# A change to a kernel

A Trainium2 kernel in raw Bass for eight cores. Each change is traced through the code before it is run; then its result is given, and at the end why.

## The inputs

From the reference program:

~~~python
kernel_name = 'mk_sandwich_d1_jaxref_1024_47e4a7'
def setup_inputs(seed: int = 0):
    np.random.seed(seed)
    _w = jnp.asarray
    def _L0_attn_setup():
        import jax, jax.numpy as jnp
        import numpy as np
        DIM = 1024
        HEADS = 16
        DIM_HEAD = 64
        B, S = (4, 2048)
        key = jax.random.key(seed)
        ks = jax.random.split(key, 6)
        sd = 1.0 / np.sqrt(DIM)
        return {'latents': jax.random.normal(ks[0], (B, S, DIM), dtype=jnp.float32), 'ln_gamma': jnp.ones((DIM,), dtype=jnp.float32), 'ln_beta': jnp.zeros((DIM,), dtype=jnp.float32), 'Wq': jax.random.normal(ks[1], (DIM, HEADS * DIM_HEAD), dtype=jnp.float32) * sd, 'Wk': jax.random.normal(ks[2], (DIM, HEADS * DIM_HEAD), dtype=jnp.float32) * sd, 'Wv': jax.random.normal(ks[3], (DIM, HEADS * DIM_HEAD), dtype=jnp.float32) * sd, 'Wo': jax.random.normal(ks[4], (HEADS * DIM_HEAD, DIM), dtype=jnp.float32) * sd}
    _L0_attn_in = _L0_attn_setup()
    def _L0_ffn_setup():
        import jax, jax.numpy as jnp
        import numpy as np
        DIM = 1024
        def _reference_tuple_inner(x, W_r, W_k, W_v, mu_r, mu_k):
            B, T, C = x.shape
            x_prev = jnp.concatenate([jnp.zeros((B, 1, C), x.dtype), x[:, :-1, :]], axis=1)
            xr = mu_r * x + (1.0 - mu_r) * x_prev
            xk = mu_k * x + (1.0 - mu_k) * x_prev
            r = jax.nn.sigmoid(jnp.einsum('btc,dc->btd', xr, W_r))
            k = jnp.einsum('btc,dc->btd', xk, W_k)
            k_act = jnp.square(jax.nn.relu(k))
            out = r * jnp.einsum('btc,dc->btd', k_act, W_v)
            new_state = x[:, -1, :]
            return (out, new_state)
        key = jax.random.key(seed)
        ks = jax.random.split(key, 6)
        B, T, C = (8, 2048, DIM)
        x = jax.random.normal(ks[0], (B, T, C), dtype=jnp.float32)
        s = 1.0 / np.sqrt(C)
        W_r = jax.random.uniform(ks[1], (C, C), jnp.float32, -s, s)
        W_k = jax.random.uniform(ks[2], (C, C), jnp.float32, -s, s)
        W_v = jax.random.uniform(ks[3], (C, C), jnp.float32, -s, s)
        mu_r = jax.random.uniform(ks[4], (C,), jnp.float32)
        mu_k = jax.random.uniform(ks[5], (C,), jnp.float32)
        return {'x': x, 'W_r': W_r, 'W_k': W_k, 'W_v': W_v, 'mu_r': mu_r, 'mu_k': mu_k}
    _L0_ffn_in = _L0_ffn_setup()
    _d = {
        "L0_attn_latents": _L0_attn_in["latents"],
        "L0_attn_ln_gamma": _L0_attn_in["ln_gamma"],
        "L0_attn_ln_beta": _L0_attn_in["ln_beta"],
        "L0_attn_Wq": _L0_attn_in["Wq"],
        "L0_attn_Wk": _L0_attn_in["Wk"],
        "L0_attn_Wv": _L0_attn_in["Wv"],
        "L0_attn_Wo": _L0_attn_in["Wo"],
        "L0_ffn_W_r": _L0_ffn_in["W_r"],
        "L0_ffn_W_k": _L0_ffn_in["W_k"],
        "L0_ffn_W_v": _L0_ffn_in["W_v"],
        "L0_ffn_mu_r": _L0_ffn_in["mu_r"],
        "L0_ffn_mu_k": _L0_ffn_in["mu_k"],
    }
    _x0 = _d["L0_attn_latents"]
    _d["L0_attn_latents"] = jax.random.normal(jax.random.fold_in(jax.random.key(seed), 1), (8, 4096, 1024), dtype=_x0.dtype)
    del _x0
    return _d
~~~

## The kernel

This version passes the check below. Parts that the changes do not touch are left out, as marked.

~~~python
import itertools
import numpy as np
from contextlib import ExitStack
import concourse.bass as bass
import concourse.mybir as mybir
from concourse.bass_utils import run_bass_kernel_spmd
F32 = mybir.dt.float32
BF16 = mybir.dt.bfloat16
AF = mybir.ActivationFunctionType
ALU = mybir.AluOpType
AX = mybir.AxisListType
EPS = 1e-5
LN8 = float(np.log(8.0))
def build_nc(S=4096, D=1024, H=16, dh=64):
    CT = D // 128
    NT = S // 128
    QC = S // 512
    KT = S // 128
    NP = H // 2
    EC = D // 512
    NPAIR = QC * NP
    NK = NP * KT
    VW = 2 * (dh + 1)
    nc = bass.Bass("TRN2", target_bir_lowering=False)
    x_h = nc.dram_tensor("x", [S, D], F32, kind="ExternalInput").ap()
    w_h = {n: nc.dram_tensor(n, [D, D], F32, kind="ExternalInput").ap()
           for n in ("wq", "wk", "wv", "wo", "wrt", "wkt", "wvt")}
    gam_h = nc.dram_tensor("gamma", [128, CT], F32, kind="ExternalInput").ap()
    bet_h = nc.dram_tensor("beta", [128, CT], F32, kind="ExternalInput").ap()
    mur_h = nc.dram_tensor("mur", [128, CT], F32, kind="ExternalInput").ap()
    muk_h = nc.dram_tensor("muk", [128, CT], F32, kind="ExternalInput").ap()
    out_h = nc.dram_tensor("out", [S, D], F32, kind="ExternalOutput").ap()
    qt_h = nc.dram_tensor("qt_h", [NP * 128, S], BF16, kind="Internal").ap()
    kt_h = nc.dram_tensor("kt_h", [NP * 128, S], BF16, kind="Internal").ap()
    v_h = nc.dram_tensor("v_h", [NP, 128, KT * VW], BF16, kind="Internal").ap()
    wb_h = {n: nc.dram_tensor(n + "_b", [D, D], BF16, kind="Internal").ap()
            for n in ("wo", "wrt", "wkt", "wvt")}
    x1_h = nc.dram_tensor("x1_h", [S, D], F32, kind="Internal").ap()
    with ExitStack() as top:
        E = top.enter_context
        def sem(name):
            return E(nc.semaphore(name))
        def sems(name, n):
            return [E(nc.semaphore(name + str(i))) for i in range(n)]
        d_const = sem("d_const")
        d_x = sems("d_x", 4)
        d_win = {n: sem("d_" + n) for n in ("wk", "wq", "wv")}
        d_wb = sem("d_wb")
        d_kqs = sems("d_kqs", NP)
        d_vs = sems("d_vs", 2)
        d_kv = sems("d_kv", 2)
        d_w = sems("d_w", 2)
        d_xr = sems("d_xr", 3)
        d_x1s = sems("d_x1s", 3)
        d_x1c = sems("d_x1c", 2)
        d_out = sems("d_out", 2)
        s_ident = sem("s_ident")
        s_stat = sem("s_stat")
# ... lines 59 to 72 left out
        s_root = sem("s_root")
        s_spread = sem("s_spread")
        s_bias_mm = sem("s_bias_mm")
        s_bias = sem("s_bias")
        s_sct = sem("s_sct")
        s_exp = sem("s_exp")
        s_av = sem("s_av")
        s_oev = sem("s_oev")
        s_at = sem("s_at")
        s_bgmm = sems("s_bgmm", 2)
        s_bgfree = sems("s_bgfree", 2)
        s_var1 = sem("s_var1")
        s_rs1 = sem("s_rs1")
        s_x1 = sem("s_x1")
        s_var2 = sem("s_var2")
        s_rs2 = sem("s_rs2")
        s_xn = sem("s_xn")
# ... lines 90 to 95 left out
        P = E(ExitStack()).enter_context
        ident_sb = P(nc.sbuf_tensor("ident_sb", [128, 128], BF16))
        onesb_sb = P(nc.sbuf_tensor("onesb_sb", [128, 1], BF16))
        onesf_sb = P(nc.sbuf_tensor("onesf_sb", [128, 128], F32))
        bias_sb = P(nc.sbuf_tensor("bias_sb", [128, NP], F32))
        mur_sb = P(nc.sbuf_tensor("mur_sb", [128, CT], F32))
        muk_sb = P(nc.sbuf_tensor("muk_sb", [128, CT], F32))
        ceps_sb = P(nc.sbuf_tensor("ceps_sb", [128, 1], F32))
        ceps2_sb = P(nc.sbuf_tensor("ceps2_sb", [128, 1], F32))
        ceps4_sb = P(nc.sbuf_tensor("ceps4_sb", [128, 1], F32))
        cln8_sb = P(nc.sbuf_tensor("cln8_sb", [128, 1], F32))
        st_sb = [P(nc.sbuf_tensor(f"st{i}", [128, 12], F32)) for i in range(2)]
        mv_sb = [P(nc.sbuf_tensor(f"mv{i}", [128, 2], F32)) for i in range(2)]
        rs_sb = [P(nc.sbuf_tensor(f"rs{i}", [128, 1], F32)) for i in range(2)]
        mv1_sb = [P(nc.sbuf_tensor(f"mv1_{i}", [128, 2], F32)) for i in range(2)]
        rs1_sb = [P(nc.sbuf_tensor(f"rs1_{i}", [128, 1], F32)) for i in range(2)]
        mv2_sb = [P(nc.sbuf_tensor(f"mv2_{i}", [128, 2], F32)) for i in range(2)]
        rs2_sb = [P(nc.sbuf_tensor(f"rs2_{i}", [128, 1], F32)) for i in range(2)]
        mv3_sb = [P(nc.sbuf_tensor(f"mv3_{i}", [128, 2], F32)) for i in range(2)]
        rs3_sb = [P(nc.sbuf_tensor(f"rs3_{i}", [128, 1], F32)) for i in range(2)]
        kT_sb = P(nc.sbuf_tensor("kT_sb", [128, 2 * S], BF16))
        v_sb = P(nc.sbuf_tensor("v_sb", [128, 2 * KT * VW], BF16))
        q_sb = P(nc.sbuf_tensor("q_sb", [128, 2 * 512], BF16))
        exp_sb = P(nc.sbuf_tensor("exp_sb", [128, 3 * 1024], BF16))
        stage_sb = [P(nc.sbuf_tensor(f"stage{i}", [128, 512], F32)) for i in range(2)]
        bc_sb = [P(nc.sbuf_tensor(f"bc{i}", [64, 512], F32)) for i in range(2)]
        at_sb = P(nc.sbuf_tensor("at_sb", [128, 2 * NP * 512], BF16))
        start = ExitStack()
        A = start.enter_context
        identf_sb = A(nc.sbuf_tensor("identf_sb", [128, 128], BF16))
        gam_sb = A(nc.sbuf_tensor("gam_sb", [128, CT], F32))
        bet_sb = A(nc.sbuf_tensor("bet_sb", [128, CT], F32))
        betb_sb = A(nc.sbuf_tensor("betb_sb", [128, CT], BF16))
        betr_sb = A(nc.sbuf_tensor("betr_sb", [128, CT * 128], BF16))
        bqk_sb = A(nc.sbuf_tensor("bqk_sb", [128, 2 * NP], F32))
        bvb_sb = A(nc.sbuf_tensor("bvb_sb", [128, D], F32))
        w_sb = {n: A(nc.sbuf_tensor(n + "_sb", [128, CT * D], BF16)) for n in ("wk", "wq", "wv")}
        x_sb = A(nc.sbuf_tensor("x_sb", [128, 4 * D], F32))
        xa_sb = A(nc.sbuf_tensor("xa_sb", [128, 4 * D], BF16))
        xT_sb = A(nc.sbuf_tensor("xT_sb", [128, 2 * CT * 512], BF16))
        kq_sb = A(nc.sbuf_tensor("kq_sb", [128, NP * 512], BF16))
        sq_sb = A(nc.sbuf_tensor("sq_sb", [128, NP * 512], BF16))
        vst_sb = A(nc.sbuf_tensor("vst_sb", [128, 2 * NP * 4 * VW], BF16))
        nmax_sb = A(nc.sbuf_tensor("nmax_sb", [128, 4 * QC], F32))
        nall_sb = A(nc.sbuf_tensor("nall_sb", [128, 4], F32))
        prod_sb = A(nc.sbuf_tensor("prod_sb", [128, 2], F32))
        root_sb = A(nc.sbuf_tensor("root_sb", [128, 2], F32))
        spread_sb = A(nc.sbuf_tensor("spread_sb", [128, NP], F32))
        ps_pj = A(nc.psum_tensor("ps_pj", [128, 2048], F32))
        ps_t = [A(nc.psum_tensor(f"ps_t{i}", [128, 1024], BF16)) for i in range(2)]
        ps_f = A(nc.psum_tensor("ps_f", [128, 512], F32))
        ps_n = A(nc.psum_tensor("ps_n", [128, 512], F32))
        start.close()
        wr_sb = P(nc.sbuf_tensor("wr_sb", [128, 2 * CT * D], BF16))
        xnT_sb = P(nc.sbuf_tensor("xnT_sb", [128, CT * 514], BF16))
        xrT_sb = P(nc.sbuf_tensor("xrT_sb", [128, CT * 512], BF16))
        xkT_sb = P(nc.sbuf_tensor("xkT_sb", [128, CT * 512], BF16))
        dm_sb = P(nc.sbuf_tensor("dm_sb", [128, 2 * 512], BF16))
        kact_sb = P(nc.sbuf_tensor("kact_sb", [128, CT * 512], BF16))
        k1_sb = P(nc.sbuf_tensor("k1_sb", [128, 2 * 512], BF16))
        rt_sb = P(nc.sbuf_tensor("rt_sb", [128, 4 * D], BF16))
        orow_sb = P(nc.sbuf_tensor("orow_sb", [128, 2 * D], F32))
        grow_sb = P(nc.sbuf_tensor("grow_sb", [128, 2 * D], F32))
        x1_sb = P(nc.sbuf_tensor("x1_sb", [128, 3 * D], F32))
        x1c_sb = P(nc.sbuf_tensor("x1c_sb", [128, 2 * D], F32))
        xn_sb = P(nc.sbuf_tensor("xn_sb", [128, 4 * D], BF16))
        ps_sc = P(nc.psum_tensor("ps_sc", [128, 2048], F32))
        alias = ExitStack()
        ps_tb = [alias.enter_context(nc.psum_tensor(f"ps_tb{i}", [128, 1024], BF16)) for i in range(2)]
        alias.close()
        ps_bg = [P(nc.psum_tensor(f"ps_bg{i}", [128, 512], F32)) for i in range(2)]
        ps_o = [P(nc.psum_tensor(f"ps_o{i}", [128, 512], F32)) for i in range(2)]
        def landed(n, ring, size=16):
            return size * (n // ring + 1)
        def exp_n(idx, kt):
            return idx * KT + kt + 1
        UNITS = 3 * NP
        NUNIT = QC * UNITS
        def group_at(qc, p):
            ch = qc - 1
            if p < 8:
                return "o", ch, p
            if p < 12:
                return ("v", ch - 1, p - 8) if ch >= 1 else None
            if p < 16:
                return "t", ch, p - 12
            if p < 20:
                return ("v", ch - 1, p - 12) if ch >= 1 else None
            if p < 28:
                return "r", ch, p - 20
            if p < 36:
                return "k", ch, p - 28
            return "v", ch, p - 36
        def period(qc):
            return 44 if qc == QC else 36
        number = {}
        for qc in range(1, QC + 1):
            for p in range(period(qc)):
                if group_at(qc, p):
                    number[group_at(qc, p)] = len(number)
        K0 = 14
        def quota(k):
            return max(0, k - K0) * 36 * 8 // (NK - K0)
        kend = {}
        for k in range(NK):
            for m in range(quota(k), quota(k + 1)):
                if m % 8 == 7:
                    kend[m // 8] = k
        ends_at = {k: [p for p in kend if kend[p] == k] for k in range(NK)}
        def bg_done(e, kind, ch, g):
            n = number[kind, ch, g]
            e.wait_ge(s_bgmm[n % 2], n // 2 + 1)
        def sync_prog(e):
            for i in range(NT):
                if i >= 4:
                    e.wait_ge(s_xa, i - 3)
                e.dma_start(out=x_sb[:, i % 4 * D:(i % 4 + 1) * D],
                            in_=x_h[i * 128:(i + 1) * 128, :]).then_inc(d_x[i % 4], 16)
            def kv_load(idx):
                qc, pj, sl = idx // NP, idx % NP, idx % 2
                if idx >= 2:
                    e.wait_ge(s_av, 2 * (idx - 1))
                e.dma_start(out=q_sb[:, sl * 512:(sl + 1) * 512],
                            in_=qt_h[pj * 128:(pj + 1) * 128, qc * 512:(qc + 1) * 512]).then_inc(d_kv[sl], 16)
                e.dma_start(out=kT_sb[:, sl * S:(sl + 1) * S],
                            in_=kt_h[pj * 128:(pj + 1) * 128, :]).then_inc(d_kv[sl], 16)
                e.dma_start(out=v_sb[:, sl * KT * VW:(sl + 1) * KT * VW], in_=v_h[pj]).then_inc(d_kv[sl], 16)
            def w_load(name, slot):
                e.dma_start(out=wr_sb[:, slot * CT * D:(slot + 1) * CT * D].rearrange("p (c d) -> p c d", d=D),
                            in_=wb_h[name].rearrange("(c p) d -> p c d", p=128)).then_inc(d_w[slot], 16)
            def x_load(t):
                if t >= 3:
                    e.wait_ge(d_x1s[t % 3], landed(t - 3, 3))
                    e.wait_ge(s_xn, t - 2)
                e.dma_start(out=x1_sb[:, t % 3 * D:(t % 3 + 1) * D],
                            in_=x_h[t * 128:(t + 1) * 128, :]).then_inc(d_xr[t % 3], 16)
            def x1c_load(t):
                e.wait_ge(d_x1s[t % 3], landed(t, 3))
                if t >= 2:
                    e.wait_ge(s_out, t - 1)
                e.dma_start(out=x1c_sb[:, t % 2 * D:(t % 2 + 1) * D],
                            in_=x1_h[t * 128:(t + 1) * 128, :]).then_inc(d_x1c[t % 2], 16)
# ... lines 238 to 241 left out
            kv_load(0)
            for idx in range(NPAIR):
                qc, pj = idx // NP, idx % NP
                ch = qc - 1
                if idx + 1 < NPAIR:
                    kv_load(idx + 1)
                if pj == 0 and ch >= 1:
                    bg_done(e, "k", ch - 1, 7)
                    w_load("wvt", 1)
                if pj == 0 and ch >= 0:
                    for it in range(3):
                        x_load(4 * ch + it)
# ... lines 254 to 321 left out
            def x1_store(t):
                e.wait_ge(s_x1, t + 1)
                e.dma_start(out=x1_h[t * 128:(t + 1) * 128, :],
                            in_=x1_sb[:, t % 3 * D:(t % 3 + 1) * D]).then_inc(d_x1s[t % 3], 16)
            def out_store(t):
                e.wait_ge(s_out, t + 1)
                e.dma_start(out=out_h[t * 128:(t + 1) * 128, :],
                            in_=grow_sb[:, t % 2 * D:(t % 2 + 1) * D]).then_inc(d_out[t % 2], 16)
            def stores(qc, p):
                ch = qc - 1
                if p in (2, 4, 6, 8):
                    x1_store(4 * ch + (p - 2) // 2)
                if p in (10, 12, 18, 20) and ch >= 1:
                    out_store(4 * (ch - 1) + (10, 12, 18, 20).index(p))
                if p in (38, 40, 42):
                    out_store(4 * ch + (p - 38) // 2)
# ... lines 338 to 345 left out
        def vector_prog(e):
# ... lines 347 to 358 left out
            def stats(src, off, mv, done):
                st = st_sb[next(turn) % 2]
                for half in range(EC):
                    e.bn_stats(st[:, half * 6:half * 6 + 6], src[:, off + half * 512:off + (half + 1) * 512])
                e.drain()
                e.bn_aggr(mv[:], st[:, 0:6 * EC]).then_inc(done, 1)
            def x_stats(t):
                e.wait_ge(d_x[t % 4], landed(t, 4))
                stats(x_sb, t % 4 * D, mv_sb[t % 2], s_stat)
            def x_apply(t):
                e.wait_ge(s_rstd, t + 1)
                if t >= 4:
                    e.wait_ge(s_tr, t - 3)
                o = t % 4 * D
                e.tensor_scalar(xa_sb[:, o:o + D], x_sb[:, o:o + D], mv_sb[t % 2][:, 0:1], rs_sb[t % 2][:],
                                ALU.subtract, ALU.mult).then_inc(s_xa, 1)
            def take_tile(t):
                e.wait_ge(s_tr, t + 1)
                xo = t // 4 % 2 * CT * 512
                e.tensor_copy(xT_sb[:, xo:xo + CT * 512].rearrange("p (c s) -> p c s", s=512)
                              [:, :, t % 4 * 128:(t % 4 + 1) * 128],
                              ps_t[t % 2][:].rearrange("p (c s) -> p c s", s=128)).then_inc(s_trv, 1)
            def fold(name):
                for c in range(CT):
                    e.tensor_scalar_mul(w_sb[name][:, c * D:(c + 1) * D], w_sb[name][:, c * D:(c + 1) * D],
                                        gam_sb[:, c:c + 1]).then_inc(s_fold, 1)
# ... lines 385 to 397 left out
            for n in range(QC):
                for u in range(UNITS):
# ... lines 400 to 420 left out
                    else:
                        it, ec = o // EC, o % EC
                        if o == 0 and n >= 2:
                            e.wait_ge(d_vs[n % 2], landed(n - 2, 2))
                        vo = n % 2 * NP * 4 * VW
                        e.tensor_tensor(
                            vst_sb[:, vo:vo + NP * 4 * VW].rearrange("p (a t h w) -> p a t h w", a=NP, t=4, h=2)
                            [:, ec * 4:(ec + 1) * 4, it, :, 0:dh],
                            bank.rearrange("p (a h w) -> p a h w", a=4, h=2),
# ... lines 430 to 450 left out
            e.wait_ge(s_root, 1)
            for half in range(2):
                e.tensor_scalar(spread_sb[:, half * 4:(half + 1) * 4], ident_sb[:, 0:128:32],
                                root_sb[:, half:half + 1], -1.0, ALU.mult, ALU.mult).then_inc(s_spread, 1)
            e.wait_ge(s_bias_mm, 1)
            e.tensor_copy(bias_sb[:], ps_f[:, 0:NP]).then_inc(s_bias, 1)
            def pair_out(idx):
                if idx >= 1:
                    e.wait_ge(s_at, 2 * idx)
                e.wait_ge(s_av, 2 * (idx + 1))
                for r2 in range(2):
                    e.tensor_copy(stage_sb[r2][0:65, :], ps_o[r2][0:65, :]).then_inc(s_oev, 1)
                e.drain()
            def pair_rec(r2):
                e.reciprocal(stage_sb[r2][64:65, :], stage_sb[r2][64:65, :])
            def pair_norm(idx):
                ao = (idx // NP % 2 * NP + idx % NP) * 512
                e.drain()
                for r2 in range(2):
                    for h in range(2):
                        e.stream_shuffle(bc_sb[r2][32 * h:32 * h + 32, :], stage_sb[r2][64:96, :], [0] * 32)
                e.drain()
                for r2 in range(2):
                    e.tensor_tensor(at_sb[r2 * 64:(r2 + 1) * 64, ao:ao + 512], stage_sb[r2][0:64, :],
                                    bc_sb[r2][:], ALU.mult).then_inc(s_at, 1)
            def residual1(t):
                oo, xo = t % 2 * D, t % 3 * D
                e.wait_ge(s_rs1, t + 1)
                e.tensor_scalar(orow_sb[:, oo:oo + D], orow_sb[:, oo:oo + D], mv1_sb[t % 2][:, 0:1],
                                rs1_sb[t % 2][:], ALU.subtract, ALU.mult)
                e.drain()
                e.wait_ge(d_xr[t % 3], landed(t, 3))
                e.tensor_tensor(x1_sb[:, xo:xo + D], x1_sb[:, xo:xo + D], orow_sb[:, oo:oo + D],
                                ALU.add).then_inc(s_x1, 1)
                e.drain()
                stats(x1_sb, xo, mv2_sb[t % 2], s_var2)
            def norm2(t):
                xo = t % 3 * D
                e.wait_ge(s_rs2, t + 1)
                e.tensor_scalar(xn_sb[:, t % 4 * D:(t % 4 + 1) * D], x1_sb[:, xo:xo + D], mv2_sb[t % 2][:, 0:1],
                                rs2_sb[t % 2][:], ALU.subtract, ALU.mult).then_inc(s_xn, 1)
            def mixes(ch, c0):
                e.drain()
                for c in range(c0, c0 + 4):
                    a, b = c * 514 + 2, c * 514 + 1
                    dm = dm_sb[:, c % 2 * 512:(c % 2 + 1) * 512]
                    e.tensor_sub(dm, xnT_sb[:, a:a + 512], xnT_sb[:, b:b + 512])
                    e.drain()
                    e.scalar_tensor_tensor(xrT_sb[:, c * 512:(c + 1) * 512], dm, mur_sb[:, c:c + 1],
                                           xnT_sb[:, b:b + 512], ALU.mult, ALU.add)
                    e.scalar_tensor_tensor(xkT_sb[:, c * 512:(c + 1) * 512], dm, muk_sb[:, c:c + 1],
                                           xnT_sb[:, b:b + 512], ALU.mult, ALU.add).then_inc(s_mix, 1)
            def final(t):
                go = t % 2 * D
                e.wait_ge(s_rs3, t + 1)
                e.tensor_scalar(grow_sb[:, go:go + D], grow_sb[:, go:go + D], mv3_sb[t % 2][:, 0:1],
                                rs3_sb[t % 2][:], ALU.subtract, ALU.mult)
                e.drain()
                e.wait_ge(d_x1c[t % 2], landed(t, 2))
                e.tensor_tensor(grow_sb[:, go:go + D], grow_sb[:, go:go + D], x1c_sb[:, go:go + D],
                                ALU.add).then_inc(s_out, 1)
            def take_group(kind, ch, g):
                n = number[kind, ch, g]
                ps, free = ps_bg[n % 2], s_bgfree[n % 2]
                t, ec = 4 * ch + g // 2, g % 2
                if kind == "r":
                    return
                bg_done(e, kind, ch, g)
                if kind == "o":
                    oo = t % 2 * D
                    e.tensor_copy(orow_sb[:, oo + ec * 512:oo + (ec + 1) * 512], ps[:]).then_inc(free, 1)
                    if ec == 1:
                        e.drain()
                        stats(orow_sb, oo, mv1_sb[t % 2], s_var1)
                elif kind == "t":
                    if g == 0:
                        e.drain()
                        seam = xnT_sb[:].rearrange("p (c s) -> p c s", s=514)
                        if ch == 0:
                            e.memset(seam[:, :, 1:2], 0.0)
                        else:
                            e.tensor_copy(seam[:, :, 1:2], seam[:, :, 513:514])
                        e.drain()
                    e.tensor_copy(xnT_sb[:].rearrange("p (c s) -> p c s", s=514)
                                  [:, :, 2 + g * 128:2 + (g + 1) * 128],
                                  ps_tb[n % 2][:].rearrange("p (c s) -> p c s", s=128)).then_inc(free, 1)
                elif kind == "k":
                    k1 = k1_sb[:, g % 2 * 512:(g % 2 + 1) * 512]
                    e.tensor_scalar_max(k1, ps[:], 0.0).then_inc(free, 1)
                    e.drain()
                    e.tensor_mul(kact_sb[:, g * 512:(g + 1) * 512], k1, k1).then_inc(s_kact, 1)
                else:
                    go = t % 2 * D
                    if ec == 0 and t >= 2:
                        e.wait_ge(d_out[t % 2], landed(t - 2, 2))
                    e.scalar_tensor_tensor(grow_sb[:, go + ec * 512:go + (ec + 1) * 512],
                                           rt_sb[:, g * 512:(g + 1) * 512], 1.0, ps[:],
                                           ALU.add, ALU.mult).then_inc(free, 1)
                    if ec == 1:
                        e.drain()
                        stats(grow_sb, go, mv3_sb[t % 2], s_var3)
            def position(qc, p):
                ch = qc - 1
                if group_at(qc, p):
                    take_group(*group_at(qc, p))
                if p in (2, 4, 6, 8):
                    residual1(4 * ch + (p - 2) // 2)
                if p in (3, 5, 7, 9):
                    norm2(4 * ch + (p - 3) // 2)
                if p in (15, 16):
                    mixes(ch, (p - 15) * 4)
                if p in (10, 12, 18, 20) and ch >= 1:
                    final(4 * (ch - 1) + (10, 12, 18, 20).index(p))
                if p in (38, 40, 42):
                    final(4 * ch + (p - 38) // 2)
            for qc in range(QC):
                for k in range(NK):
                    idx = qc * NP + k // KT
                    if k % KT == 0 and idx >= 1:
                        pair_out(idx - 1)
                    if k % KT in (1, 5) and idx >= 1:
                        pair_rec(k % KT // 5)
                    if k % KT == 9 and idx >= 1:
                        pair_norm(idx - 1)
                    for p in ends_at[k]:
                        if qc >= 1:
                            position(qc, p)
            pair_out(NPAIR - 1)
            pair_rec(0)
            pair_rec(1)
            pair_norm(NPAIR - 1)
            for p in range(period(QC)):
                position(QC, p)
            final(NT - 1)
        def scalar_prog(e):
            def rstd_x(t):
                e.wait_ge(s_stat, t + 1)
                if t >= 2:
                    e.wait_ge(s_xa, t - 1)
                e.activation(rs_sb[t % 2][:], mv_sb[t % 2][:, 1:2], AF.Ln, scale=(1.0 + EPS), bias=ceps2_sb[:])
                e.drain()
                e.activation(rs_sb[t % 2][:], rs_sb[t % 2][:], AF.Exp, scale=-0.5).then_inc(s_rstd, 1)
            for t in range(4):
                rstd_x(t)
            for n in range(QC):
                for u in range(UNITS):
                    unit, o = n * UNITS + u, u % NP
                    if u < 2 * NP:
                        e.wait_ge(s_pjv, unit + 1)
                        dst = kt_h if u < NP else qt_h
                        e.dma_start(out=dst[o * 128:(o + 1) * 128, n * 512:(n + 1) * 512],
                                    in_=kq_sb[:, o * 512:(o + 1) * 512]).then_inc(d_kqs[o], 16)
                    if n + 1 < QC and u % 6 == 2:
                        rstd_x(4 * (n + 1) + u // 6)
                e.wait_ge(s_pjv, (n + 1) * UNITS)
                vo = n % 2 * NP * 4 * VW
                e.dma_start(out=v_h.rearrange("a p w -> p a w")[:, :, n * 4 * VW:(n + 1) * 4 * VW],
                            in_=vst_sb[:, vo:vo + NP * 4 * VW].rearrange("p (a w) -> p a w", a=NP)
                            ).then_inc(d_vs[n % 2], 16)
            e.wait_ge(s_prod, 1)
            e.activation(root_sb[:], prod_sb[:], AF.Ln)
            e.drain()
            e.activation(root_sb[:], root_sb[:], AF.Exp, scale=0.5, bias=cln8_sb[:]).then_inc(s_root, 1)
            def rstd(t, mv, rs, eps, ready, done):
                e.wait_ge(ready, t + 1)
                e.activation(rs[t % 2][:], mv[t % 2][:, 1:2], AF.Ln, bias=eps[:])
                e.drain()
                e.activation(rs[t % 2][:], rs[t % 2][:], AF.Exp, scale=-0.5).then_inc(done, 1)
            def tanh(ch, g):
                n = number["r", ch, g]
                bg_done(e, "r", ch, g)
                if g == 0 and ch >= 1:
                    bg_done(e, "v", ch - 1, 7)
                    e.wait_ge(s_var3, 4 * ch)
                e.activation(rt_sb[:, g * 512:(g + 1) * 512], ps_bg[n % 2][:], AF.Tanh,
                             scale=0.5).then_inc(s_bgfree[n % 2], 1)
            def position(qc, p, part):
                ch = qc - 1
                item = group_at(qc, p)
                if part == 1 and item and item[0] == "r":
                    tanh(item[1], item[2])
                if part == 3 and p in (1, 3, 5, 7):
                    rstd(4 * ch + p // 2, mv1_sb, rs1_sb, ceps_sb, s_var1, s_rs1)
                if part == 3 and item and item[0] == "v" and item[2] % 2 == 1:
                    rstd(4 * item[1] + item[2] // 2, mv3_sb, rs3_sb, ceps4_sb, s_var3, s_rs3)
                if part == 5 and p in (2, 4, 6, 8):
                    rstd(4 * ch + (p - 2) // 2, mv2_sb, rs2_sb, ceps_sb, s_var2, s_rs2)
            for qc in range(QC):
                for k in range(NK):
                    kt, idx = k % KT, qc * NP + k // KT
                    e.wait_ge(s_sct, exp_n(idx, kt))
                    if idx == 0 and kt == 0:
                        e.wait_ge(s_bias, 1)
                    if idx >= 1 and kt < 2:
                        e.wait_ge(s_av, 2 * idx - 1 + kt)
                    bp, eo = kt % 2 * 1024, kt % 3 * 1024
                    e.activation(exp_sb[:, eo:eo + 1024], ps_sc[:, bp:bp + 1024], AF.Exp,
                                 bias=bias_sb[:, k // KT:k // KT + 1], scale=0.125).then_inc(s_exp, 1)
                    if qc >= 1:
                        for part in (1, 3, 5):
                            for p in ends_at.get(k - part, []):
                                position(qc, p, part)
            for p in range(period(QC)):
                for part in (1, 3, 5):
                    position(QC, p, part)
        def tensor_prog(e):
            def give_tile(t):
                e.wait_ge(s_xa, t + 1)
                if t >= 2:
                    e.wait_ge(s_trv, t - 1)
                for c in range(CT):
                    xo = t % 4 * D + c * 128
                    mm = e.transpose(ps_t[t % 2][:, c * 128:(c + 1) * 128], xa_sb[:, xo:xo + 128], ident_sb[:])
                mm.then_inc(s_tr, 1)
            def norm_mm(n, grp):
                if n or grp:
                    e.wait_ge(s_nmax, n * 4 + grp)
                for j in range(4):
                    o = (4 * grp + j) % NP
                    e.wait_ge(s_sq, n * 2 * NP + 4 * grp + j + 1)
                    e.matmul(ps_n[32 * j:32 * j + 1, :], onesb_sb[:], sq_sb[:, o * 512:(o + 1) * 512],
                             start=True, stop=True).then_inc(s_nrm, 1)
            e.wait_ge(s_ident, 2)
            e.wait_ge(s_vones, 1)
# ... lines 675 to 677 left out
            for n in range(QC):
                xo = n % 2 * CT * 512
                for u in range(UNITS):
                    unit, o = n * UNITS + u, u % NP
                    name = ("wk", "wq", "wv")[u // NP]
                    if n == 0 and u in (0, NP):
                        e.wait_ge(d_win[name], 16 * CT)
                        for j in range(NP):
                            for c in range(CT):
                                mm = e.matmul(ps_f[:, u + j:u + j + 1],
                                              w_sb[name][:, c * D + j * 128:c * D + (j + 1) * 128],
                                              betb_sb[:, c:c + 1], start=(c == 0), stop=(c == CT - 1))
                        mm.then_inc(s_fold_mm, 1)
                        e.wait_ge(s_fold, (u // NP + 1) * CT)
                    if n == 0 and u == 2 * NP:
                        e.wait_ge(d_win[name], 16 * CT)
                        for ec in range(EC):
                            if ec:
                                e.wait_ge(s_fold, 2 * CT + ec)
                            for c in range(CT):
                                mm = e.matmul(ps_f[:], betr_sb[:, c * 128:(c + 1) * 128],
                                              w_sb[name][:, c * D + ec * 512:c * D + (ec + 1) * 512],
                                              start=(c == 0), stop=(c == CT - 1))
                            mm.then_inc(s_fold_mm, 1)
                        e.wait_ge(s_fold, 3 * CT + EC)
                    if u == 0:
# ... lines 704 to 711 left out
                    for c in range(CT):
                        if u < 2 * NP:
                            mm = e.matmul(bank, w_sb[name][:, c * D + o * 128:c * D + (o + 1) * 128],
                                          xT_sb[:, xo + c * 512:xo + (c + 1) * 512],
                                          start=(c == 0), stop=(c == CT - 1))
                        else:
                            it, ec = o // EC, o % EC
                            mm = e.matmul(bank, xT_sb[:, xo + c * 512 + it * 128:xo + c * 512 + (it + 1) * 128],
                                          w_sb[name][:, c * D + ec * 512:c * D + (ec + 1) * 512],
                                          start=(c == 0), stop=(c == CT - 1))
                    mm.then_inc(s_pj, 1)
            e.wait_ge(s_spread, 2)
            e.matmul(ps_f[:, 0:NP], onesf_sb[:], spread_sb[:], start=True, stop=True).then_inc(s_bias_mm, 1)
            def av(idx, kt):
                sl, eo = idx % 2, kt % 3 * 1024
                e.wait_ge(s_exp, exp_n(idx, kt))
                if kt == 0 and idx >= 1:
                    e.wait_ge(s_oev, 2 * idx)
                for r2 in range(2):
                    vo = sl * KT * VW + kt * VW + r2 * 65
                    mm = e.matmul(ps_o[r2][0:65, :], v_sb[:, vo:vo + 65],
                                  exp_sb[:, eo + r2 * 512:eo + (r2 + 1) * 512],
                                  start=(kt == 0), stop=(kt == KT - 1))
                if kt >= KT - 2:
                    mm.then_inc(s_av, 1)
            def row_mm(kind, ch, g, c):
                n = number[kind, ch, g]
                ps = ps_bg[n % 2]
                if c == 0:
                    if n >= 2:
                        e.wait_ge(s_bgfree[n % 2], n // 2)
                    if kind == "o" and g == 0:
                        e.wait_ge(s_at, 2 * NP * (ch + 1))
                        e.wait_ge(d_w[0], 16 * (2 * ch + 1))
                    if kind == "r" and g == 0:
                        e.wait_ge(s_mix, CT * (ch + 1))
                        e.wait_ge(d_w[0], 16 * (2 * ch + 2))
                    if kind == "k" and g == 0:
                        e.wait_ge(d_w[1], 16 * (2 * ch + 1))
                    if kind == "v" and g == 0:
                        e.wait_ge(s_kact, CT * (ch + 1))
                        if ch < QC - 1:
                            e.wait_ge(d_w[1], 16 * (2 * ch + 2))
                        else:
                            e.wait_ge(d_w[0], 16 * (2 * ch + 3))
                    if kind == "t":
                        e.wait_ge(s_xn, 4 * ch + g + 1)
                first, last = c == 0, c == CT - 1
                it, ec = g // 2, g % 2
                w0 = c * D
                w1 = CT * D + c * D
                if kind == "o":
                    ao = (ch % 2 * NP + c) * 512 + it * 128
                    mm = e.matmul(ps[:], at_sb[:, ao:ao + 128], wr_sb[:, w0 + ec * 512:w0 + (ec + 1) * 512],
                                  start=first, stop=last)
                elif kind == "t":
                    mm = e.transpose(ps_tb[n % 2][:, c * 128:(c + 1) * 128],
                                     xn_sb[:, g * D + c * 128:g * D + (c + 1) * 128], ident_sb[:])
                elif kind == "r":
                    mm = e.matmul(ps[:], xrT_sb[:, c * 512 + it * 128:c * 512 + (it + 1) * 128],
                                  wr_sb[:, w0 + ec * 512:w0 + (ec + 1) * 512], start=first, stop=last)
                elif kind == "k":
                    mm = e.matmul(ps[:], wr_sb[:, w1 + g * 128:w1 + (g + 1) * 128],
                                  xkT_sb[:, c * 512:(c + 1) * 512], start=first, stop=last)
                else:
                    wv = w1 if ch < QC - 1 else w0
                    mm = e.matmul(ps[:], kact_sb[:, c * 512 + it * 128:c * 512 + (it + 1) * 128],
                                  wr_sb[:, wv + ec * 512:wv + (ec + 1) * 512], start=first, stop=last)
                if last:
                    mm.then_inc(s_bgmm[n % 2], 1)
            e.wait_ge(s_bias, 1)
            for qc in range(QC):
                for k in range(NK):
                    kt, idx = k % KT, qc * NP + k // KT
                    n = idx * KT + kt
                    sl = idx % 2
                    if n >= 2:
                        e.wait_ge(s_exp, n - 1)
                    if kt == 0:
                        e.wait_ge(d_kv[sl], landed(idx, 2, 48))
                    bp = kt % 2 * 1024
                    for r2 in range(2):
                        lo = r2 * 64
                        mm = e.matmul(ps_sc[:, bp + r2 * 512:bp + (r2 + 1) * 512],
                                      kT_sb[lo:lo + 64, sl * S + kt * 128:sl * S + (kt + 1) * 128],
                                      q_sb[lo:lo + 64, sl * 512:(sl + 1) * 512], start=True, stop=True)
                    mm.then_inc(s_sct, 1)
                    if kt == 0 and idx >= 1:
                        av(idx - 1, KT - 2)
                        av(idx - 1, KT - 1)
                    if kt >= 2:
                        av(idx, kt - 2)
                    if qc >= 1:
                        for m in range(quota(k), quota(k + 1)):
                            if group_at(qc, m // 8):
                                row_mm(*group_at(qc, m // 8), m % 8)
            av(NPAIR - 1, KT - 2)
            av(NPAIR - 1, KT - 1)
            for p in range(period(QC)):
                for c in range(CT):
                    row_mm(*group_at(QC, p), c)
        block.sync(sync_prog)
        block.gpsimd(gpsimd_prog)
        block.vector(vector_prog)
        block.scalar(scalar_prog)
        block.tensor(tensor_prog)
    return nc
def _prep_inputs(L0_attn_latents, L0_attn_ln_gamma, L0_attn_ln_beta, L0_attn_Wq,
                 L0_attn_Wk, L0_attn_Wv, L0_attn_Wo, L0_ffn_W_r, L0_ffn_W_k,
                 L0_ffn_W_v, L0_ffn_mu_r, L0_ffn_mu_k):
    D = np.asarray(L0_attn_Wq).shape[0]
    CT = D // 128
# ... lines 824 to 833 left out
    x = f(L0_attn_latents)
    return x, com
def kernel(**inputs):
    x, com = _prep_inputs(**inputs)
    B, S, D = x.shape
    nc = build_nc(S=S, D=D, H=D // 64, dh=64)
    in_maps = [dict(com, x=np.ascontiguousarray(x[b])) for b in range(B)]
    res = run_bass_kernel_spmd(nc, in_maps, core_ids=list(range(B)))
    return np.stack([np.asarray(r["out"], dtype=np.float32) for r in res.results], axis=0)
~~~

## The check

Each version is built for the chip and then run in the instruction-level simulator with its race detector on. The run must end, and the outputs must be finite and agree with the reference within bounds. A version can fail by a data race, a semaphore race, a deadlock, NaN or inf, wrong values, a read of memory that it has not written, or a refusal by the build. The simulator fills memory that was never written with NaN and refuses most reads of bytes that still belong to an earlier tile.

## Change 1, to the kernel above

~~~diff
--- before.py
+++ after.py
@@ -79,8 +79,8 @@
         s_av = sem("s_av")
         s_oev = sem("s_oev")
         s_at = sem("s_at")
-        s_bgmm = sems("s_bgmm", 2)
-        s_bgfree = sems("s_bgfree", 2)
+        s_bgmm = sem("s_bgmm")
+        s_bgfree = sem("s_bgfree")
         s_var1 = sem("s_var1")
         s_rs1 = sem("s_rs1")
         s_x1 = sem("s_x1")
@@ -116,7 +116,7 @@
         kT_sb = P(nc.sbuf_tensor("kT_sb", [128, 2 * S], BF16))
         v_sb = P(nc.sbuf_tensor("v_sb", [128, 2 * KT * VW], BF16))
         q_sb = P(nc.sbuf_tensor("q_sb", [128, 2 * 512], BF16))
-        exp_sb = P(nc.sbuf_tensor("exp_sb", [128, 3 * 1024], BF16))
+        exp_sb = P(nc.sbuf_tensor("exp_sb", [128, 4 * 1024], BF16))
         stage_sb = [P(nc.sbuf_tensor(f"stage{i}", [128, 512], F32)) for i in range(2)]
         bc_sb = [P(nc.sbuf_tensor(f"bc{i}", [64, 512], F32)) for i in range(2)]
         at_sb = P(nc.sbuf_tensor("at_sb", [128, 2 * NP * 512], BF16))
@@ -161,10 +161,10 @@
         xn_sb = P(nc.sbuf_tensor("xn_sb", [128, 4 * D], BF16))
         ps_sc = P(nc.psum_tensor("ps_sc", [128, 2048], F32))
         alias = ExitStack()
-        ps_tb = [alias.enter_context(nc.psum_tensor(f"ps_tb{i}", [128, 1024], BF16)) for i in range(2)]
+        ps_tb = alias.enter_context(nc.psum_tensor("ps_tb", [128, 1024], BF16))
         alias.close()
-        ps_bg = [P(nc.psum_tensor(f"ps_bg{i}", [128, 512], F32)) for i in range(2)]
-        ps_o = [P(nc.psum_tensor(f"ps_o{i}", [128, 512], F32)) for i in range(2)]
+        ps_bg = P(nc.psum_tensor("ps_bg", [128, 512], F32))
+        ps_o = [P(nc.psum_tensor(f"ps_o{i}", [128, 512], F32)) for i in range(3)]
         def landed(n, ring, size=16):
             return size * (n // ring + 1)
         def exp_n(idx, kt):
@@ -193,18 +193,18 @@
             for p in range(period(qc)):
                 if group_at(qc, p):
                     number[group_at(qc, p)] = len(number)
-        K0 = 14
-        def quota(k):
-            return max(0, k - K0) * 36 * 8 // (NK - K0)
-        kend = {}
-        for k in range(NK):
-            for m in range(quota(k), quota(k + 1)):
-                if m % 8 == 7:
-                    kend[m // 8] = k
-        ends_at = {k: [p for p in kend if kend[p] == k] for k in range(NK)}
+        BATCHES = (0, 9, 9, 10, 9, 10, 9, 10)
+        batch_at = {}
+        for pj, count in enumerate(BATCHES):
+            for kt in [2 + i * 30 // count for i in range(count)] or (13, 16, 20, 23, 27, 30):
+                batch_at[pj * KT + kt] = len(batch_at)
+        assert len(batch_at) == 2 * 36
+        ends_at = {k: [batch_at[k] // 2] if batch_at.get(k, 0) % 2 else [] for k in range(NK)}
+        def o_bank(idx, r2):
+            return ps_o[(2 * idx + r2) % 3]
         def bg_done(e, kind, ch, g):
             n = number[kind, ch, g]
-            e.wait_ge(s_bgmm[n % 2], n // 2 + 1)
+            e.wait_ge(s_bgmm, n + 1)
         def sync_prog(e):
             for i in range(NT):
                 if i >= 4:
@@ -214,7 +214,7 @@
             def kv_load(idx):
                 qc, pj, sl = idx // NP, idx % NP, idx % 2
                 if idx >= 2:
-                    e.wait_ge(s_av, 2 * (idx - 1))
+                    e.wait_ge(s_av, idx - 1)
                 e.dma_start(out=q_sb[:, sl * 512:(sl + 1) * 512],
                             in_=qt_h[pj * 128:(pj + 1) * 128, qc * 512:(qc + 1) * 512]).then_inc(d_kv[sl], 16)
                 e.dma_start(out=kT_sb[:, sl * S:(sl + 1) * S],
@@ -457,9 +457,9 @@
             def pair_out(idx):
                 if idx >= 1:
                     e.wait_ge(s_at, 2 * idx)
-                e.wait_ge(s_av, 2 * (idx + 1))
+                e.wait_ge(s_av, idx + 1)
                 for r2 in range(2):
-                    e.tensor_copy(stage_sb[r2][0:65, :], ps_o[r2][0:65, :]).then_inc(s_oev, 1)
+                    e.tensor_copy(stage_sb[r2][0:65, :], o_bank(idx, r2)[0:65, :]).then_inc(s_oev, 1)
                 e.drain()
             def pair_rec(r2):
                 e.reciprocal(stage_sb[r2][64:65, :], stage_sb[r2][64:65, :])
@@ -510,8 +510,7 @@
                 e.tensor_tensor(grow_sb[:, go:go + D], grow_sb[:, go:go + D], x1c_sb[:, go:go + D],
                                 ALU.add).then_inc(s_out, 1)
             def take_group(kind, ch, g):
-                n = number[kind, ch, g]
-                ps, free = ps_bg[n % 2], s_bgfree[n % 2]
+                ps, free = ps_bg, s_bgfree
                 t, ec = 4 * ch + g // 2, g % 2
                 if kind == "r":
                     return
@@ -533,7 +532,7 @@
                         e.drain()
                     e.tensor_copy(xnT_sb[:].rearrange("p (c s) -> p c s", s=514)
                                   [:, :, 2 + g * 128:2 + (g + 1) * 128],
-                                  ps_tb[n % 2][:].rearrange("p (c s) -> p c s", s=128)).then_inc(free, 1)
+                                  ps_tb[:].rearrange("p (c s) -> p c s", s=128)).then_inc(free, 1)
                 elif kind == "k":
                     k1 = k1_sb[:, g % 2 * 512:(g % 2 + 1) * 512]
                     e.tensor_scalar_max(k1, ps[:], 0.0).then_inc(free, 1)
@@ -566,10 +565,10 @@
             for qc in range(QC):
                 for k in range(NK):
                     idx = qc * NP + k // KT
-                    if k % KT == 0 and idx >= 1:
+                    if k % KT == 2 and idx >= 1:
                         pair_out(idx - 1)
-                    if k % KT in (1, 5) and idx >= 1:
-                        pair_rec(k % KT // 5)
+                    if k % KT in (3, 6) and idx >= 1:
+                        pair_rec(k % KT // 6)
                     if k % KT == 9 and idx >= 1:
                         pair_norm(idx - 1)
                     for p in ends_at[k]:
@@ -617,13 +616,12 @@
                 e.drain()
                 e.activation(rs[t % 2][:], rs[t % 2][:], AF.Exp, scale=-0.5).then_inc(done, 1)
             def tanh(ch, g):
-                n = number["r", ch, g]
                 bg_done(e, "r", ch, g)
                 if g == 0 and ch >= 1:
                     bg_done(e, "v", ch - 1, 7)
                     e.wait_ge(s_var3, 4 * ch)
-                e.activation(rt_sb[:, g * 512:(g + 1) * 512], ps_bg[n % 2][:], AF.Tanh,
-                             scale=0.5).then_inc(s_bgfree[n % 2], 1)
+                e.activation(rt_sb[:, g * 512:(g + 1) * 512], ps_bg[:], AF.Tanh,
+                             scale=0.5).then_inc(s_bgfree, 1)
             def position(qc, p, part):
                 ch = qc - 1
                 item = group_at(qc, p)
@@ -641,9 +639,7 @@
                     e.wait_ge(s_sct, exp_n(idx, kt))
                     if idx == 0 and kt == 0:
                         e.wait_ge(s_bias, 1)
-                    if idx >= 1 and kt < 2:
-                        e.wait_ge(s_av, 2 * idx - 1 + kt)
-                    bp, eo = kt % 2 * 1024, kt % 3 * 1024
+                    bp, eo = kt % 2 * 1024, kt % 4 * 1024
                     e.activation(exp_sb[:, eo:eo + 1024], ps_sc[:, bp:bp + 1024], AF.Exp,
                                  bias=bias_sb[:, k // KT:k // KT + 1], scale=0.125).then_inc(s_exp, 1)
                     if qc >= 1:
@@ -722,24 +718,29 @@
                     mm.then_inc(s_pj, 1)
             e.wait_ge(s_spread, 2)
             e.matmul(ps_f[:, 0:NP], onesf_sb[:], spread_sb[:], start=True, stop=True).then_inc(s_bias_mm, 1)
-            def av(idx, kt):
-                sl, eo = idx % 2, kt % 3 * 1024
-                e.wait_ge(s_exp, exp_n(idx, kt))
-                if kt == 0 and idx >= 1:
-                    e.wait_ge(s_oev, 2 * idx)
-                for r2 in range(2):
-                    vo = sl * KT * VW + kt * VW + r2 * 65
-                    mm = e.matmul(ps_o[r2][0:65, :], v_sb[:, vo:vo + 65],
-                                  exp_sb[:, eo + r2 * 512:eo + (r2 + 1) * 512],
-                                  start=(kt == 0), stop=(kt == KT - 1))
-                if kt >= KT - 2:
+            def av_half(n, second):
+                idx, kt = n // KT, n % KT
+                if not second:
+                    e.wait_ge(s_exp, exp_n(idx, kt))
+                    if kt == 0 and idx >= 1:
+                        e.wait_ge(s_oev, 2 * idx - 1)
+                straight = (n % 2 == 0) != second
+                for half in range(2):
+                    r2 = half if straight else 1 - half
+                    lo = half * 64
+                    vo = idx % 2 * KT * VW + kt * VW + r2 * 65
+                    eo = kt % 4 * 1024 + r2 * 512
+                    mm = e.matmul(o_bank(idx, r2)[0:65, :], v_sb[lo:lo + 64, vo:vo + 65],
+                                  exp_sb[lo:lo + 64, eo:eo + 512], start=(kt == 0 and not second),
+                                  stop=(kt == KT - 1 and second))
+                if second and kt == KT - 1:
                     mm.then_inc(s_av, 1)
             def row_mm(kind, ch, g, c):
                 n = number[kind, ch, g]
-                ps = ps_bg[n % 2]
+                ps = ps_bg
                 if c == 0:
-                    if n >= 2:
-                        e.wait_ge(s_bgfree[n % 2], n // 2)
+                    if n >= 1:
+                        e.wait_ge(s_bgfree, n)
                     if kind == "o" and g == 0:
                         e.wait_ge(s_at, 2 * NP * (ch + 1))
                         e.wait_ge(d_w[0], 16 * (2 * ch + 1))
@@ -765,7 +766,7 @@
                     mm = e.matmul(ps[:], at_sb[:, ao:ao + 128], wr_sb[:, w0 + ec * 512:w0 + (ec + 1) * 512],
                                   start=first, stop=last)
                 elif kind == "t":
-                    mm = e.transpose(ps_tb[n % 2][:, c * 128:(c + 1) * 128],
+                    mm = e.transpose(ps_tb[:, c * 128:(c + 1) * 128],
                                      xn_sb[:, g * D + c * 128:g * D + (c + 1) * 128], ident_sb[:])
                 elif kind == "r":
                     mm = e.matmul(ps[:], xrT_sb[:, c * 512 + it * 128:c * 512 + (it + 1) * 128],
@@ -778,7 +779,7 @@
                     mm = e.matmul(ps[:], kact_sb[:, c * 512 + it * 128:c * 512 + (it + 1) * 128],
                                   wr_sb[:, wv + ec * 512:wv + (ec + 1) * 512], start=first, stop=last)
                 if last:
-                    mm.then_inc(s_bgmm[n % 2], 1)
+                    mm.then_inc(s_bgmm, 1)
             e.wait_ge(s_bias, 1)
             for qc in range(QC):
                 for k in range(NK):
@@ -796,17 +797,18 @@
                                       kT_sb[lo:lo + 64, sl * S + kt * 128:sl * S + (kt + 1) * 128],
                                       q_sb[lo:lo + 64, sl * 512:(sl + 1) * 512], start=True, stop=True)
                     mm.then_inc(s_sct, 1)
-                    if kt == 0 and idx >= 1:
-                        av(idx - 1, KT - 2)
-                        av(idx - 1, KT - 1)
-                    if kt >= 2:
-                        av(idx, kt - 2)
-                    if qc >= 1:
-                        for m in range(quota(k), quota(k + 1)):
-                            if group_at(qc, m // 8):
-                                row_mm(*group_at(qc, m // 8), m % 8)
-            av(NPAIR - 1, KT - 2)
-            av(NPAIR - 1, KT - 1)
+                    if n >= 3:
+                        av_half(n - 3, True)
+                    if qc >= 1 and k in batch_at and group_at(qc, batch_at[k] // 2):
+                        for c in range(4):
+                            row_mm(*group_at(qc, batch_at[k] // 2), batch_at[k] % 2 * 4 + c)
+                    if n >= 2:
+                        av_half(n - 2, False)
+            n = NPAIR * KT
+            av_half(n - 3, True)
+            av_half(n - 2, True)
+            av_half(n - 1, False)
+            av_half(n - 1, True)
             for p in range(period(QC)):
                 for c in range(CT):
                     row_mm(*group_at(QC, p), c)
~~~

### Trace

1. Hunks in order.
- `s_bgmm`, `s_bgfree`: two-element lists become single semaphores.
- `exp_sb`: 3 to 4 slots of 1024 BF16.
- `ps_tb`, `ps_bg`: one bank instead of two; `ps_o`: three banks.
- `quota`/`kend` replaced by `BATCHES`, `batch_at`, `ends_at`; `o_bank(idx, r2)` added; `bg_done` waits `n + 1`.
- `kv_load` and `pair_out` count `s_av` once per pair; `pair_out` moves to kt 2, `pair_rec` to kt 3 and 6.
- `take_group`, `tanh`, `row_mm` use the single bank and semaphores.
- ACT drops its `s_av` wait; exp slot is `kt % 4`.
- `av` becomes `av_half(n, second)`, with 64-row operands.
- The PE loop runs second half of n-3, a batch of four background matmuls, first half of n-2; a four-call tail follows.

2. Space. PSUM: `ps_sc` 4 banks + `ps_bg` 1 + `ps_o` 3 = 8, all of them. `ps_tb` is [128,1024] BF16, 2048 bytes, one bank aliased with `ps_bg`. SBUF grows 2 KiB. The start phase holds about 67840 (large persistent buffers) + 129280 (start buffers) + under 3 KiB of small ones, near 200 KB, against about 208 KiB (212992 bytes) usable. It fits by more than 10 KiB.

3. Do the batches cover 36 groups? `BATCHES[0]` is 0, so the empty list gives way to the six entries 13, 16, 20, 23, 27, 30. The others sum to 66, so 72 in total and the assert holds. Group 0 runs at k = 13 and 16, group 7 at k = 60 and 66, group 35 at k = 250 and 253. No division by zero occurs, because `range(0)` is empty.

4. Single background bank. Group n's first matmul waits `s_bgfree >= n`; each group is freed once, by DVE or by ACT's `tanh`. Group n can be freed only after its matmuls, which needed all earlier frees. The increments of the two engines are therefore chained, and no wait can be met by a wrong mix. Can `tanh` be late? It runs after exp k+1, whose scores PE issues ahead of the next batch, at least three steps later. Closed.

5. Do the new positions make DVE wait on ACT across the pair boundary? Group 1 ends at 23, its `rstd` comes at 26, and `residual1` runs at group 2's end, 30. Group 2's second `rstd` is at 35 and `norm2` at 37. Group 6: 57 + 5 = 62 against 66. Group 8: 72 + 5 = 77 against 79. Group 11: 92 + 3 = 95 against 101. Each producer precedes its consumer, so DVE reaches `pair_out` at kt 2. Some of `sync_prog` is left out; group ends stay within a few k of the former ones where compared (group 7: 66 against 67).

6. Pair change on the banks. Pair idx uses banks 2·idx and 2·idx+1 mod 3. Pair 1 uses banks 2 and 0, and waits `s_oev >= 1`: the copy of pair 0's bank 0. DVE may still be copying bank 1, which pair 1 does not write. Pair 2 uses banks 1 and 2 and waits for 3, which covers pair 0's bank 1 and pair 1's bank 2. `s_av` for pair 0 rises at n = 34 (second half of 31), before the first half of n = 32 in that same iteration, so DVE can serve the wait. Closed.

7. Row tiles on one bank. In one call rows 0-63 and rows 64-127 go to different banks. The PSUM page of the Trainium skill warns that different row tiles writing one bank × quadrant at once collide. From second half of m to first half of m+1, `straight` is (m odd) in both, so each row tile keeps its bank. Between first and second half of one m the mapping flips, but two 512-column score matmuls, one per row tile, stand between. At a pair change the shared bank is behind the `s_oev` wait. In the loop this holds as far as the in-order PE starts allow. `start` falls on the first write of each bank, `stop` on the last.

8. The exp ring. Exp n overwrites slot n % 4, last read for n-4. The second half of n-4 is issued in iteration n-1, before the scores of n, and ACT waits for those scores through `s_sct`. Since matmuls complete in program order, the dropped `s_av` wait is covered. 32 is a multiple of 4, so pair changes keep the ring. Closed.

9. The last trip. Let N = NPAIR·KT = 2048. At n = 2047 the loop issues `av_half(2044, True)` and `av_half(2045, False)`. Pending work is then: 2045 second, 2046 first, 2046 second, 2047 first, 2047 second. The tail issues `av_half(n - 3, True)` = 2045 second, `av_half(n - 2, True)` = 2046 second, then both halves of 2047. `av_half(2046, False)` is nowhere.

10. What goes with the missing call? The wait `e.wait_ge(s_exp, exp_n(idx, kt))` sits under `if not second`. For 2046 it would be `s_exp >= 2047`. What has PE waited for when it issues the second half of 2046? The scores at n = 2047 waited `n - 1` = 2046; first half of 2045 waited 2046. The value 2046 covers exp 0 to 2045 only. No batch is at k = 255 (the last is 253), and the second half of 2045 waits for nothing. So PE reads `exp_sb` slot 2046 % 4 = 2 while ACT may still be writing exp 2046 to it. The later wait for 2048 belongs to the first half of 2047, after these reads.

11. Could some other edge order it? ACT's write of exp 2046 needs `s_sct >= 2047`, which is PE to ACT, the wrong direction. `s_oev`, `s_bgfree` and `d_kv` say nothing about that exp. The read is unordered with the write on every schedule.

12. The omitted half also drops 64 keys per head of tile 30 from both numerator and denominator, for the last pair's two heads and last 512 queries. That is finite, about an eighth of the deviation in those heads, so wrong values would stand behind the race. No NaN follows: slot 2 holds either old exps or new ones.

13. Weighing. The ring, banks, semaphores and schedule close in the steady loop. The tail has one certain fault: the unguarded read of exp 2046, which the race detector meets before any output is compared. The forecast is a data race on `exp_sb` between ACT and PE, with the missing contribution as the second fault.

Verdict before the run: it fails with a data race (chance of passing: 3 in 100).

### Result

The version failed with a data race.

~~~text
PsumBankConflict: PSUM bank conflict (core 0): PE WRITE(ps_o1) and the earlier PE WRITE(ps_o1) both use PSUM bank 6, partitions 0-31, and nothing orders them: the earlier instruction is PE instruction #2073 and engine PE is only synchronized with PE instructions through #2069. PSUM collision: two Tensor Engine matmuls from different row tiles (stationary operands at SBUF partitions 64 and 0, tiling mode 64x128) write the same PSUM bank quadrant (partitions 0-64 and 0-64) without ordering. The PE array runs different row tiles of one tiling mode concurrently; on trn2 this is NRT error 1004 (PSUM_COLLISION) at 4 or more fp32 columns per matmul and silently wrong sums at 1-2 columns.
Prior Instruction I-12558 :  PE Matmult out=[dt.float32@ps_o1_set:[[512, 65], [1, 512]]] in=[dt.bfloat16@exp_sb_set+262656:[[4096, 64], [1, 512]], dt.bfloat16@v_sb_set+532545:[[8320, 64], [1, 65]]] start_tensor_calc=True stop_tensor_calc=False tile_size=(64, 128) tile_position=(64, 0) 
Current Instruction I-12562 :  PE Matmult out=[dt.float32@ps_o1_set:[[512, 65], [1, 512]]] in=[dt.bfloat16@exp_sb_set+512:[[4096, 64], [1, 512]], dt.bfloat16@v_sb_set+65:[[8320, 64], [1, 65]]] start_tensor_calc=False stop_tensor_calc=False tile_size=(64, 128) tile_position=(0, 0) 
~~~

## Trying a fix

The message names two PE writes to `ps_o1`, bank 6. The offset 262656 is row 64, slot 0, `r2` 1 of `exp_sb`: the first half of m = 0, issued in iteration 2. The offset 512 is row 0 of the same slot: its second half, issued in iteration 3. The flip in `straight = (n % 2 == 0) != second` moves the bank from row tile 64 to row tile 0. Two score matmuls between them give queue order only. The wait for two exps confirms PE through the scores of iteration 1, #2069, not #2073. Each second half has this gap. A repair can make it wait for its first half's completion; with the split kept, each bank needs both row halves, so the flip stays. The tail also omits `av_half(n - 2, False)`, leaving exp 2046 unguarded and unsummed.

~~~diff
--- before.py
+++ after.py
@@ -78,4 +78,5 @@
         s_exp = sem("s_exp")
         s_av = sem("s_av")
+        s_half = sem("s_half")
         s_oev = sem("s_oev")
         s_at = sem("s_at")
@@ -725,4 +726,6 @@
                     if kt == 0 and idx >= 1:
                         e.wait_ge(s_oev, 2 * idx - 1)
+                else:
+                    e.wait_ge(s_half, n + 1)
                 straight = (n % 2 == 0) != second
                 for half in range(2):
@@ -734,4 +737,6 @@
                                   exp_sb[lo:lo + 64, eo:eo + 512], start=(kt == 0 and not second),
                                   stop=(kt == KT - 1 and second))
+                if not second:
+                    mm.then_inc(s_half, 1)
                 if second and kt == KT - 1:
                     mm.then_inc(s_av, 1)
@@ -807,4 +812,5 @@
             n = NPAIR * KT
             av_half(n - 3, True)
+            av_half(n - 2, False)
             av_half(n - 2, True)
             av_half(n - 1, False)
~~~

Each first half raises `s_half` once, on its last matmul, so `n + 1` is exact and always issued earlier on PE: no deadlock. Between second half m and first half m+1 each row tile keeps its bank; a pair change passes through `s_av` and `s_oev`. The tail now issues every half once. Two semaphores were dropped and one comes back. The remaining risk is a fault in left-out lines or in the new batch positions, hidden by this early stop. Chance of passing: 85 in 100.

The patched version passed the check.

The run confirms the `s_half` wait together with the restored tail call; neither was tested alone, and the patched version was not run on a chip. The patch cures the bank fault by completion. It gives up overlap between a tile's first and second halves, not between the row tiles of one call. "unsummed" is too strong for exp 2046: its second half was still summed. The printed code shows no further place to mend; the left-out lines were not read.

## Why change 1 failed

The rule that decides the case comes from the message and the PSUM page of the Trainium skill: different row tiles of one tiling mode may not write one bank × quadrant at once, and software must order them; queue order does not.

Before the change, `av` used 128 rows, one row tile, and the tail called it for both remaining tiles, each after its own `s_exp` wait. The second fault has its own rule: a read of `exp_sb` needs a wait that counts the exp that wrote it.

A chip is exposed: the page reports error 1004 for such overlaps. Whether the score matmuls separate this pair in time is not run, but in the failing version's tail the second halves of 2045 and 2046 flip back to back.

The trace in hindsight. The forecast was reached by a wrong cause: the trace names the late read of exp 2046, while the message reports two PE writes to `ps_o1` at n = 0.

Step 7 met the real place and closed it wrongly: "In the loop this holds as far as the in-order PE starts allow". Starting in order does not keep row tiles apart, and the score matmuls carry no completion wait for the first half. It also left the row tiles of the tail unexamined.

Step 13 is false in "The ring, banks, semaphores and schedule close in the steady loop" and "The tail has one certain fault": the bank does not close, and the tail flips tiles too.

Steps 9 to 12 found a genuine second fault in the code, the missing first half of 2046, which the failing run stopped too early to show; the patched version adds it. Step 12's "about an eighth" is an estimate.

To carry over. When matmuls of different row tiles of one tiling mode write one PSUM bank × quadrant, as here where the halves of a split contraction swap banks, look for a completion wait or an explicit drain between each two such writes, drain code included; intervening matmuls on the queue are neither.
